# A change to a kernel

A Trainium2 kernel in Tile for eight cores. Each change is traced through the code before it is run; then its result is given, and at the end why.

## The inputs

From the reference program:

~~~python
kernel_name = 'mk_adj_preln_d1_adj_r2_3937d6'
_drawn_inputs = setup_float32
def setup_float32(seed: int=0):
    np.random.seed(seed)
    _w = jnp.asarray
    def _rec_inputs():
        import jax
        import jax.numpy as jnp
        _gk = jax.random.key(0)
        x = 7.22e-05 + 1 * jax.random.normal(jax.random.fold_in(_gk, 1), (8, 2048, 128), jnp.float32)
        _a = jax.random.bernoulli(jax.random.fold_in(_gk, 2), 0.000976562, (2048, 2048))
        _a = jnp.logical_or(_a, jnp.swapaxes(_a, -1, -2))
        _a = jnp.logical_or(_a, jnp.eye(2048, dtype=bool))
        _af = _a.astype(jnp.float32)
        _af = _af * jax.random.uniform(jax.random.fold_in(_gk, 3), (2048, 2048), jnp.float32, 0.05, 0.119748)
        adj = _af
        return (x, adj)
    x, adj = _rec_inputs()
    def _L0_gnn_setup():
        import jax, jax.numpy as jnp
        import numpy as np
        B, N, F_IN, F_OUT = (8, 2048, 128, 128)
        key = jax.random.key(0)
        k1, k2, k3 = jax.random.split(key, 3)
        H = jax.random.normal(k1, (B, N, F_IN), dtype=jnp.float32)
        W = jax.random.normal(k2, (F_IN, F_OUT), dtype=jnp.float32) * (1.0 / np.sqrt(F_IN))
        A = jax.random.normal(k3, (N, N), dtype=jnp.float32) * (1.414 * np.sqrt(2.0 / (N + N)))
        return {'H': H, 'W': W, 'A': A}
    _L0_gnn_all = _L0_gnn_setup()
    _L0_gnn_in = {k: v for k, v in _L0_gnn_all.items() if k in ('W',)}
    del _L0_gnn_all
    return {'x': x, 'adj': adj, 'L0_gnn_W': _L0_gnn_in['W']}
def setup_float32(seed=0):
    import zlib
    import numpy as np
    out = dict(_drawn_inputs(seed))
    spreads = {}
    factors = {}
    for name, (base, spread) in spreads.items():
        noise = np.random.default_rng([zlib.crc32(name.encode()), seed]).standard_normal(out[name].shape)
        drawn = base * np.exp(spread * noise) if base else spread * noise
        out[name] = jnp.asarray(drawn.astype(out[name].dtype))
    for name, factor in factors.items():
        out[name] = (out[name] * factor).astype(out[name].dtype)
    return out
def setup_inputs():
    return {k: jnp.asarray(v).astype(jnp.bfloat16) for k, v in setup_float32(0).items()}
~~~

## The kernel

This version passes the check below.

~~~python
from concourse import bass, mybir
from concourse.libnrt import ArmIdentity, get_dma_mask_from_physical
from concourse.masks import make_identity
F32 = mybir.dt.float32
BF = mybir.dt.bfloat16
ALU = mybir.AluOpType
ACT = mybir.ActivationFunctionType
AX = mybir.AxisListType
ET = mybir.EngineType
B, N, F = 8, 2048, 128
NR = 8
NB = N // NR
T = 16
EPS = 1e-5
N_ARMS = 512
WARM1 = 24
WARM2 = 6
TINY = 1e-37
def input_shard_spec():
    return {"x": (None, ("core_a", "core_b", "hbm"), None)}
def _chip_of(arm):
    base = arm.logical - arm.logical % 8
    first = arm.pa.phys - arm.pa.pnc
    chip = {}
    for k in range(N_ARMS):
        a = ArmIdentity(k, n=N_ARMS)
        if base <= a.logical < base + 8 and a.node_id_4 == arm.node_id_4:
            chip[a.logical - base] = a.pa
    assert len(chip) == 8 and all(p.rid == arm.pa.rid for p in chip.values())
    return chip
def _plan():
    plan = {}
    for k in range(N_ARMS):
        arm = ArmIdentity(k, n=N_ARMS)
        chip = _chip_of(arm)
        masks = {r: get_dma_mask_from_physical(chip[r].phys, chip[0].phys) for r in range(1, NR)}
        plan[arm.logical, arm.node_id_4] = (arm.logical % 8, chip[0], masks)
    return plan
PLAN = _plan()
def kernel(tc, ins, outs):
    nc = tc.nc
    x, adj, W = ins["x"], ins["adj"], ins["L0_gnn_W"]
    out = outs[0]
    from contextlib import ExitStack
    with ExitStack() as st:
        pool = st.enter_context(tc.sbuf_pool(name="sb", bufs=1))
        psp = st.enter_context(tc.psum_pool(name="psp", bufs=8))
        zsp = st.enter_context(tc.sbuf_pool(name="zs", bufs=3))
        def bank():
            return psp.tile([128, 512], F32, name="bank")
        H = [pool.tile([128, T, F], BF, name=f"H{b}") for b in range(B)]
        G = [pool.tile([128, NR, 2 * F], BF, name=f"G{b}") for b in range(B)]
        O = [pool.tile([128, 2 * F], BF, name=f"O{b}") for b in range(B)]
        da = pool.tile([128, T], F32, name="da")
        tcc = st.enter_context(
            tc.collective(
                replica_groups=[list(range(8))],
                shared_outs=[h[:] for h in H] + [g[:] for g in G] + [da[:]],
                sems=20,
            )
        )
        sem_d, sem_lh, sem_lo = tcc.sems[17:20]
        xs = pool.tile([128, B, 2, F], BF, name="xs")
        xf = xs[:].rearrange("p b j f -> p b (j f)")
        xv = x[:, :, :].rearrange("b (p j) f -> p b (j f)", j=2)
        for k in range(2):
            nc.scalar.dma_start(out=xf[:, 2 * k : 2 * k + 2, :], in_=xv[:, 2 * k : 2 * k + 2, :])
        p_sp = nc.sync.partition_id()
        p_dve = nc.vector.partition_id()
        acol = pool.tile([128, T, NB], BF, name="acol")
        arow = [pool.tile([128, N], BF, name=f"arow{i}") for i in range(2)]
        acol_src = adj[:, bass.ds(p_sp * NB, NB)].rearrange("(p t) n -> p t n", t=T)
        for i in range(2):
            nc.sync.dma_start(out=arow[i][:], in_=adj[bass.ds(p_sp * NB + 128 * i, 128), :])
        CUTS = (0, 4, 8, 12, 14, 16)
        for lo, hi in zip(CUTS, CUTS[1:]):
            nc.sync.dma_start(out=acol[:, lo:hi, :], in_=acol_src[:, lo:hi, :])
        nc.sync.dma_start(out=xf[:, 4:8, :], in_=xv[:, 4:8, :])
        w = pool.tile([F, F], BF, name="w")
        nc.sync.dma_start(out=w[:], in_=W[:, :])
        st.enter_context(tc.manual_schedule(engines={ET.DVE, ET.PE, ET.Activation, ET.Pool}))
        ident = pool.tile([128, 128], BF, name="ident")
        make_identity(nc, ident[:])
        ones = pool.tile([128, 128], BF, name="ones")
        nc.vector.memset(ones[:], 1.0)
        junk = pool.tile([128, 256], BF, name="junk")
        nc.vector.memset(junk[:], 0.0)
        def warm(n):
            ps = bank()
            for _ in range(n):
                nc.tensor.matmul(ps[:, 0:NB], ones[:], junk[:], start=True, stop=True)
        epst = pool.tile([128, 1], F32, name="epst")
        nc.vector.memset(epst[:], EPS)
        tiny = pool.tile([128, 1], F32, name="tiny")
        nc.vector.memset(tiny[:], TINY)
        dummy = pool.tile([128, 1], F32, name="dummy")
        nc.scalar.activation(out=dummy[:], in_=epst[:], func=ACT.Sqrt)
        mask = pool.tile([128, 16], F32, name="mask")
        nc.vector.tensor_copy(out=mask[:], in_=ident[:, bass.ds(p_dve * 16, 16)])
        warm(WARM1)
        stt = pool.tile([128, 2 * B, 6], F32, name="stats")
        small = {n: pool.tile([128, 2 * B], F32, name=n) for n in ("ms", "df", "v2", "rs", "nmr")}
        hp = pool.tile([128, B, 2, F], BF, name="hp")
        yn = pool.tile([128, B, 2, F], BF, name="yn")
        def stats(b):
            for j in range(2):
                nc.vector.bn_stats(out=stt[:, 2 * b + j, :], in_=xs[:, b, j, :])
        def moments(b0, b1):
            sl = slice(2 * b0, 2 * b1)
            ms, df, v2, rs, nmr = (small[n][:, sl] for n in ("ms", "df", "v2", "rs", "nmr"))
            q = stt[:, sl, :]
            nc.vector.tensor_tensor(out=df, in0=q[:, :, 1], in1=q[:, :, 4], op=ALU.subtract)
            nc.vector.tensor_tensor(out=v2, in0=q[:, :, 2], in1=q[:, :, 5], op=ALU.add)
            nc.vector.scalar_tensor_tensor(out=df, in0=df, scalar=0.25, in1=df, op0=ALU.mult, op1=ALU.mult)
            nc.vector.tensor_tensor(out=ms, in0=q[:, :, 1], in1=q[:, :, 4], op=ALU.add)
            nc.vector.scalar_tensor_tensor(out=v2, in0=v2, scalar=1.0 / F, in1=df, op0=ALU.mult, op1=ALU.add)
            nc.scalar.activation(out=v2, in_=v2, func=ACT.Sqrt, bias=epst[:])
            nc.vector.reciprocal(out=rs, in_=v2)
            nc.vector.scalar_tensor_tensor(out=nmr, in0=ms, scalar=-0.5, in1=rs, op0=ALU.mult, op1=ALU.mult)
        def norm_act(b):
            for j in range(2):
                k = 2 * b + j
                nc.scalar.activation(
                    out=hp[:, b, j, :], in_=xs[:, b, j, :], func=ACT.Relu,
                    scale=small["rs"][:, k : k + 1], bias=small["nmr"][:, k : k + 1],
                )
        def norm_dve(b0, b1):
            for b in range(b0, b1):
                for j in range(2):
                    k = 2 * b + j
                    nc.vector.tensor_scalar(
                        out=yn[:, b, j, :], in0=xs[:, b, j, :], scalar1=small["rs"][:, k : k + 1],
                        scalar2=small["nmr"][:, k : k + 1], op0=ALU.mult, op1=ALU.add,
                    )
            nc.vector.tensor_scalar(
                out=hp[:, b0:b1, :, :], in0=yn[:, b0:b1, :, :], scalar1=0.0, scalar2=None, op0=ALU.max
            )
        for b in range(4):
            stats(b)
        moments(0, 4)
        norm_dve(0, 2)
        for b in range(2, 4):
            norm_act(b)
        def send_h(b):
            inc = tcc.remote_dma_broadcast_einops(
                H[b][:], hp[:, b, :, :], remote_sem=tcc.sems[b], local_sem=sem_lh,
                repeat="R (q e) j f -> S (R q) (e j) f", sizes={"e": 8, "j": 2},
            )
            tcc.wait_inc(tcc.sems[b], inc, acquire=[H[b][:]])
        send_h(0)
        def half(i):
            return slice(128 * i, 128 * i + 128)
        Sf = pool.tile([128, T * (NB + 1)], BF, name="S")
        S = Sf[:, 0 : T * NB].rearrange("p (t n) -> p t n", n=NB)
        Sdiag = Sf[:, :].rearrange("p (t m) -> p t m", m=NB + 1)[:, :, 0:NB:16]
        banks = [bank() for _ in range(T // 2)]
        def rows(i):
            art = arow[i][:].rearrange("p (m t) -> p m t", t=T)
            for t in range(T):
                c = NB * (t % 2) + 128 * i
                nc.tensor.matmul(
                    banks[t // 2][:, c : c + 128], art[:, :, t], ident[:], start=(i == 0 and t % 2 == 0), stop=False
                )
        def evac(ps, t0, t1, act):
            dst = S[:, t0:t1, :]
            psv = ps.rearrange("p (k n) -> p k n", n=NB)
            if act:
                nc.scalar.activation(out=dst, in_=psv, func=ACT.Relu, scale=0.5)
            else:
                nc.vector.tensor_scalar(out=dst, in0=psv, scalar1=0.5, scalar2=0.0, op0=ALU.mult, op1=ALU.max)
        def cols(c):
            nc.tensor.matmul(banks[c][:], ident[:], acol[:, 2 * c : 2 * c + 2, :], start=False, stop=True)
            if c < T // 2 - 1:
                evac(banks[c][:], 2 * c, 2 * c + 2, c % 2 == 0)
            else:
                for k in range(2):
                    evac(banks[c][:, NB * k : NB * k + NB], 2 * c + k, 2 * c + k + 1, k == 0)
        def degree(c):
            for t in range(2 * c, 2 * c + 2):
                nc.tensor.matmul(dps, ones[:], S[:, t, :], start=(t == 0), stop=(t == T - 1))
        rows(0)
        rows(1)
        dps = bank()[:, 0:NB]
        for c in range(4):
            cols(c)
        degree(0)
        degree(1)
        cols(4)
        cols(5)
        degree(2)
        cols(6)
        degree(3)
        cols(7)
        stats(4)
        stats(5)
        for c in range(4, 8):
            degree(c)
        drec = pool.tile([128, NB], F32, name="drec")
        dsq = pool.tile([128, NB], F32, name="dsq")
        nc.scalar.activation(out=dsq[:], in_=dps, func=ACT.Sqrt, bias=tiny[:])
        dinc = tcc.remote_dma_broadcast_einops(
            da[:], dsq[0:1, :], remote_sem=sem_d, local_sem=sem_lh,
            repeat="R p (q t) -> S (R q p) t", sizes={"t": T, "q": 16},
        )
        tcc.wait_inc(sem_d, dinc, acquire=[da[:]])
        for b in range(1, 4):
            send_h(b)
        warm(WARM2)
        dtm2 = pool.tile([128, T, 16], F32, name="dtm2")
        nc.vector.scalar_tensor_tensor(
            out=dtm2[:], in0=dps.rearrange("p (q t) -> p t q", t=T), scalar=TINY,
            in1=mask[:].unsqueeze(1).to_broadcast([128, T, 16]), op0=ALU.add, op1=ALU.mult,
        )
        nc.vector.tensor_tensor(out=Sdiag, in0=Sdiag, in1=dtm2[:], op=ALU.subtract)
        dl = pool.tile([128, T], F32, name="dl")
        nc.vector.reciprocal(out=dl[:], in_=da[:])
        L = [pool.tile([128, NB], BF, name=f"L{t}") for t in range(T)]
        for t in range(T):
            if t % 3 == 2:
                nc.scalar.activation(out=L[t][:], in_=S[:, t, :], func=ACT.Copy, scale=dl[:, t : t + 1])
            else:
                nc.vector.tensor_scalar(
                    out=L[t][:], in0=S[:, t, :], scalar1=dl[:, t : t + 1], scalar2=None, op0=ALU.mult
                )
        moments(4, 6)
        for b in range(4, 6):
            norm_act(b)
            send_h(b)
        nc.vector.reciprocal(out=drec[:], in_=dsq[:])
        def post(b, z, lo, hi, zs):
            cols_ = slice(2 * lo, 2 * hi)
            nc.vector.scalar_tensor_tensor(
                out=zs[:, cols_], in0=z[:, cols_], scalar=-1.0, in1=drec[:, cols_], op0=ALU.mult, op1=ALU.mult
            )
            y = bank()
            zsv = zs[:, 0 : 2 * hi].rearrange("f (p j) -> f p j", j=2)
            for j in range(2):
                nc.tensor.matmul(y[0:hi, j * F : j * F + F], zsv[:, :, j], w[:], start=True, stop=True)
            nc.vector.scalar_tensor_tensor(
                out=O[b][lo:hi, :], in0=y[lo:hi, 0 : 2 * F], scalar=0.0, in1=xf[lo:hi, b, :],
                op0=ALU.max, op1=ALU.add,
            )
        outv = out[:, :, :].rearrange("b (r p j) f -> b p r (j f)", r=NR, j=2)
        def gather(b, lo, hi, sem, last=False):
            for arm in tc.SwitchCoreId([ET.Pool, ET.SP], n=N_ARMS):
                rank, root, masks = PLAN[arm.logical, arm.node_id_4]
                if rank == 0:
                    nc.sync.dma_start(out=outv[b, lo:hi, 0, :], in_=O[b][lo:hi, :])
                    tcc.wait_inc(sem, sum(m.bit_count() for m in masks.values()), acquire=[G[b][lo:hi, :, :]])
                    nc.sync.dma_start(out=outv[b, lo:hi, 1:, :], in_=G[b][lo:hi, 1:, :])
                else:
                    tcc.remote_dma(
                        G[b][lo:hi, rank, :], O[b][lo:hi, :], remote_sem=sem, local_sem=sem_lo,
                        pid=root.pnc, routing_id=root.rid, dma_engine_mask=masks[rank],
                    )
                    if last:
                        tcc.wait_inc(
                            sem_lo, (B + 1) * masks[rank].bit_count(),
                            acquire_for_writing=[o[:] for o in O], block_collective=True,
                        )
        def zs_tile():
            return zsp.tile([128, NB], BF, name="zs")
        prev = None
        for b in range(B - 1):
            z = bank()
            for t in range(T):
                nc.tensor.matmul(z[:, 0:NB], H[b][:, t, :], L[t][:], start=(t == 0), stop=(t == T - 1))
                if t == 5 and prev is not None:
                    post(b - 1, prev, 0, 128, zs_tile())
                    if b == 1:
                        stats(6)
                        stats(7)
                        moments(6, 8)
                        norm_act(6)
                        norm_act(7)
            if b > 0:
                gather(b - 1, 0, 128, tcc.sems[B + b - 1])
                if b + 5 < B:
                    send_h(b + 5)
            prev = z
        b = B - 1
        zs = zs_tile()
        z = [bank(), bank()]
        for i in range(2):
            for t in range(T):
                nc.tensor.matmul(
                    z[i][:, half(i)], H[b][:, t, :], L[t][:, half(i)], start=(t == 0), stop=(t == T - 1)
                )
                if t == 9:
                    if i == 0:
                        post(b - 1, prev, 0, 128, zs_tile())
                    else:
                        post(b, z[0], 0, 64, zs)
            if i == 0:
                gather(b - 1, 0, 128, tcc.sems[B + b - 1])
        gather(b, 0, 64, tcc.sems[B + b])
        post(b, z[1], 64, 128, zs)
        tcc.wait_inc(
            sem_lh, 9 * nc.gpsimd.remote_dma_broadcast_local_sem_inc,
            acquire_for_writing=[hp[:], dsq[:]], block_collective=True,
        )
        gather(b, 64, 128, tcc.sems[B + b + 1], last=True)
~~~

## The check

Each version is built for the chip and then run in the instruction-level simulator with its race detector on. The run must end, and the outputs must be finite and agree with the reference within bounds. A version can fail by a data race, a semaphore race, a deadlock, NaN or inf, wrong values, a read of memory that it has not written, or a refusal by the build. The simulator fills memory that was never written with NaN and refuses most reads of bytes that still belong to an earlier tile. Tile gives a tile its slot at its first write; tiles of one tag take their slots in the order in which the code first writes them, while other ready work may be reordered; a deadlock over slots is found when the kernel is built.

## Change 1, to the kernel above

~~~diff
--- before.py
+++ after.py
@@ -105,18 +105,32 @@
         def stats(b):
             for j in range(2):
                 nc.vector.bn_stats(out=stt[:, 2 * b + j, :], in_=xs[:, b, j, :])
-        def moments(b0, b1):
+        def moments(b0, b1, eng):
             sl = slice(2 * b0, 2 * b1)
             ms, df, v2, rs, nmr = (small[n][:, sl] for n in ("ms", "df", "v2", "rs", "nmr"))
             q = stt[:, sl, :]
-            nc.vector.tensor_tensor(out=df, in0=q[:, :, 1], in1=q[:, :, 4], op=ALU.subtract)
-            nc.vector.tensor_tensor(out=v2, in0=q[:, :, 2], in1=q[:, :, 5], op=ALU.add)
-            nc.vector.scalar_tensor_tensor(out=df, in0=df, scalar=0.25, in1=df, op0=ALU.mult, op1=ALU.mult)
-            nc.vector.tensor_tensor(out=ms, in0=q[:, :, 1], in1=q[:, :, 4], op=ALU.add)
-            nc.vector.scalar_tensor_tensor(out=v2, in0=v2, scalar=1.0 / F, in1=df, op0=ALU.mult, op1=ALU.add)
-            nc.scalar.activation(out=v2, in_=v2, func=ACT.Sqrt, bias=epst[:])
+            eng.tensor_tensor(out=df, in0=q[:, :, 1], in1=q[:, :, 4], op=ALU.subtract)
+            eng.tensor_tensor(out=v2, in0=q[:, :, 2], in1=q[:, :, 5], op=ALU.add)
+            eng.tensor_tensor(out=df, in0=df, in1=df, op=ALU.mult)
+            eng.tensor_tensor(out=ms, in0=q[:, :, 1], in1=q[:, :, 4], op=ALU.add)
+            if eng is nc.vector:
+                eng.scalar_tensor_tensor(out=v2, in0=v2, scalar=4.0 / F, in1=df, op0=ALU.mult, op1=ALU.add)
+            else:
+                eng.tensor_scalar(out=v2, in0=v2, scalar1=4.0 / F, scalar2=None, op0=ALU.mult)
+                eng.tensor_tensor(out=v2, in0=v2, in1=df, op=ALU.add)
+            nc.scalar.activation(out=v2, in_=v2, func=ACT.Sqrt, bias=epst[:], scale=0.25)
+            return ms, v2, rs, nmr
+        def finish(ms, v2, rs, nmr):
             nc.vector.reciprocal(out=rs, in_=v2)
             nc.vector.scalar_tensor_tensor(out=nmr, in0=ms, scalar=-0.5, in1=rs, op0=ALU.mult, op1=ALU.mult)
+        def norm_pool(b):
+            for j in range(2):
+                k = 2 * b + j
+                nc.gpsimd.tensor_scalar(
+                    out=yn[:, b, j, :], in0=xs[:, b, j, :], scalar1=small["rs"][:, k : k + 1],
+                    scalar2=small["nmr"][:, k : k + 1], op0=ALU.mult, op1=ALU.add,
+                )
+            nc.gpsimd.tensor_scalar(out=hp[:, b, :, :], in0=yn[:, b, :, :], scalar1=0.0, scalar2=None, op0=ALU.max)
         def norm_act(b):
             for j in range(2):
                 k = 2 * b + j
@@ -137,10 +151,9 @@
             )
         for b in range(4):
             stats(b)
-        moments(0, 4)
+        finish(*moments(0, 4, nc.vector))
         norm_dve(0, 2)
-        for b in range(2, 4):
-            norm_act(b)
+        norm_act(2)
         def send_h(b):
             inc = tcc.remote_dma_broadcast_einops(
                 H[b][:], hp[:, b, :, :], remote_sem=tcc.sems[b], local_sem=sem_lh,
@@ -148,15 +161,17 @@
             )
             tcc.wait_inc(tcc.sems[b], inc, acquire=[H[b][:]])
         send_h(0)
+        send_h(1)
+        norm_pool(3)
         def half(i):
             return slice(128 * i, 128 * i + 128)
         Sf = pool.tile([128, T * (NB + 1)], BF, name="S")
         S = Sf[:, 0 : T * NB].rearrange("p (t n) -> p t n", n=NB)
         Sdiag = Sf[:, :].rearrange("p (t m) -> p t m", m=NB + 1)[:, :, 0:NB:16]
         banks = [bank() for _ in range(T // 2)]
-        def rows(i):
+        def rows(i, lo, hi):
             art = arow[i][:].rearrange("p (m t) -> p m t", t=T)
-            for t in range(T):
+            for t in range(lo, hi):
                 c = NB * (t % 2) + 128 * i
                 nc.tensor.matmul(
                     banks[t // 2][:, c : c + 128], art[:, :, t], ident[:], start=(i == 0 and t % 2 == 0), stop=False
@@ -170,19 +185,18 @@
                 nc.vector.tensor_scalar(out=dst, in0=psv, scalar1=0.5, scalar2=0.0, op0=ALU.mult, op1=ALU.max)
         def cols(c):
             nc.tensor.matmul(banks[c][:], ident[:], acol[:, 2 * c : 2 * c + 2, :], start=False, stop=True)
-            if c < T // 2 - 1:
-                evac(banks[c][:], 2 * c, 2 * c + 2, c % 2 == 0)
-            else:
-                for k in range(2):
-                    evac(banks[c][:, NB * k : NB * k + NB], 2 * c + k, 2 * c + k + 1, k == 0)
+            evac(banks[c][:], 2 * c, 2 * c + 2, c % 2 == 0)
         def degree(c):
             for t in range(2 * c, 2 * c + 2):
                 nc.tensor.matmul(dps, ones[:], S[:, t, :], start=(t == 0), stop=(t == T - 1))
-        rows(0)
-        rows(1)
+        rows(0, 0, T)
+        rows(1, 0, 11)
         dps = bank()[:, 0:NB]
-        for c in range(4):
-            cols(c)
+        cols(0)
+        cols(1)
+        rows(1, 11, T)
+        cols(2)
+        cols(3)
         degree(0)
         degree(1)
         cols(4)
@@ -203,8 +217,9 @@
             repeat="R p (q t) -> S (R q p) t", sizes={"t": T, "q": 16},
         )
         tcc.wait_inc(sem_d, dinc, acquire=[da[:]])
-        for b in range(1, 4):
+        for b in range(2, 4):
             send_h(b)
+        late = moments(4, 6, nc.gpsimd)
         warm(WARM2)
         dtm2 = pool.tile([128, T, 16], F32, name="dtm2")
         nc.vector.scalar_tensor_tensor(
@@ -216,16 +231,18 @@
         nc.vector.reciprocal(out=dl[:], in_=da[:])
         L = [pool.tile([128, NB], BF, name=f"L{t}") for t in range(T)]
         for t in range(T):
+            if t == 6:
+                finish(*late)
+                norm_pool(5)
             if t % 3 == 2:
                 nc.scalar.activation(out=L[t][:], in_=S[:, t, :], func=ACT.Copy, scale=dl[:, t : t + 1])
             else:
                 nc.vector.tensor_scalar(
                     out=L[t][:], in0=S[:, t, :], scalar1=dl[:, t : t + 1], scalar2=None, op0=ALU.mult
                 )
-        moments(4, 6)
-        for b in range(4, 6):
-            norm_act(b)
-            send_h(b)
+        norm_act(4)
+        send_h(4)
+        send_h(5)
         nc.vector.reciprocal(out=drec[:], in_=dsq[:])
         def post(b, z, lo, hi, zs):
             cols_ = slice(2 * lo, 2 * hi)
@@ -240,12 +257,12 @@
                 out=O[b][lo:hi, :], in0=y[lo:hi, 0 : 2 * F], scalar=0.0, in1=xf[lo:hi, b, :],
                 op0=ALU.max, op1=ALU.add,
             )
+            nc.scalar.dma_start(out=outv[b, lo:hi, 0, :], in_=O[b][lo:hi, :])
         outv = out[:, :, :].rearrange("b (r p j) f -> b p r (j f)", r=NR, j=2)
         def gather(b, lo, hi, sem, last=False):
             for arm in tc.SwitchCoreId([ET.Pool, ET.SP], n=N_ARMS):
                 rank, root, masks = PLAN[arm.logical, arm.node_id_4]
                 if rank == 0:
-                    nc.sync.dma_start(out=outv[b, lo:hi, 0, :], in_=O[b][lo:hi, :])
                     tcc.wait_inc(sem, sum(m.bit_count() for m in masks.values()), acquire=[G[b][lo:hi, :, :]])
                     nc.sync.dma_start(out=outv[b, lo:hi, 1:, :], in_=G[b][lo:hi, 1:, :])
                 else:
@@ -265,18 +282,21 @@
             z = bank()
             for t in range(T):
                 nc.tensor.matmul(z[:, 0:NB], H[b][:, t, :], L[t][:], start=(t == 0), stop=(t == T - 1))
-                if t == 5 and prev is not None:
+                if t == (15 if b == 1 else 5) and prev is not None:
+                    if b == 2:
+                        norm_act(6)
+                        norm_act(7)
                     post(b - 1, prev, 0, 128, zs_tile())
                     if b == 1:
                         stats(6)
                         stats(7)
-                        moments(6, 8)
-                        norm_act(6)
-                        norm_act(7)
+                        finish(*moments(6, 8, nc.gpsimd))
             if b > 0:
+                if b == 2:
+                    send_h(6)
                 gather(b - 1, 0, 128, tcc.sems[B + b - 1])
-                if b + 5 < B:
-                    send_h(b + 5)
+                if b == 2:
+                    send_h(7)
             prev = z
         b = B - 1
         zs = zs_tile()
~~~

### Trace

1. The hunks, in order.
 - `moments` gains `eng`; the 0.25 factor moves into the Sqrt `scale`. `finish` takes the reciprocal and `nmr`. `norm_pool` is new, writing `yn` and `hp` from Pool.
 - Batch 3 moves from `norm_act` to `norm_pool(3)`; `send_h(1)` moves up.
 - `rows` takes a range; `rows(1, 11, T)` runs after `cols(1)`. The last `evac` is no longer split.
 - The later send loop becomes `range(2, 4)`; `late = moments(4, 6, nc.gpsimd)`; `finish(*late)` and `norm_pool(5)` run at t == 6 of the L loop; batch 4 stays on ACT.
 - `post` issues `nc.scalar.dma_start` to `outv[b, lo:hi, 0, :]` on every core; rank 0's SP copy goes.
 - `post(0)` moves to t == 15; `norm_act(6)` and `norm_act(7)` move to b == 2; `send_h(6)` and `send_h(7)` bracket `gather(1)`.

2. Is the new variance right? Before: v2 = (sum of columns 2 and 5)/F + 0.25·df², then sqrt(v2 + eps). Now v2 = 4/F·sum + df², and ACT computes sqrt(0.25·v2 + eps). The Trainium skill's ScalarE page gives func(scale·in + bias), so eps is not scaled and the value is the same. The Pool branch splits the multiply and add into `tensor_scalar` and `tensor_tensor`, same sum. `ms` still meets −0.5. The algebra agrees.

3. Are the Pool operands legal? `stt`, `small`, `xs`, `yn` and `hp` are all `pool.tile` in SBUF, none in PSUM. The operations are `tensor_tensor` and `tensor_scalar` with [128,1] fp32 scalars; `scalar_tensor_tensor` is kept on the Vector branch. Successive Pool operations read the same partitions that they wrote, so each Q7 core reads its own share, and the tile dependencies are tracked besides. Nothing illegal appears.

4. Who writes each `hp` slice before its send? Slices 0 and 1 come from `norm_dve(0, 2)` before `send_h(0)` and `send_h(1)`. Slice 2 comes from `norm_act(2)`, slice 3 from `norm_pool(3)`, both before the `range(2, 4)` loop. Slice 4 is `norm_act(4)`, slice 5 `norm_pool(5)`, slices 6 and 7 the ACT calls at b == 2, t == 5, before `send_h(6)` at the end of that trip. All eight are covered once. `norm_pool` writes `yn` slices 3 and 5, disjoint from DVE's 0 and 1. `rs` and `nmr` columns 0:8 precede `norm_pool(3)`; columns 8:12 precede `norm_pool(5)`; columns 12:16 are finished in trip 1 before trip 2 reads them.

5. Do the row transposes still precede their `cols`? `rows(0, 0, 16)` starts all eight banks, the start flag falling on even t only. `rows(1, 0, 11)` covers t 0 to 10. `cols(0)` needs t 0, 1 and `cols(1)` needs t 2, 3: present. t 11 to 15 follow, into banks 5, 6 and 7, not yet evacuated. `cols(5)` needs t 10, 11: present. Each piece lands in 128 columns: bank 5, t = 11 gives c = 256 + 128 = 384, to 512. No new start occurs in an open bank, so no partial sum's bits are cleared. `evac` for c = 7 takes 512 columns to `S[:, 14:16, :]` on DVE since 7 % 2 = 1; shape [128, 2, 256] matches.

6. Bank slots: `warm` takes one, `banks` eight, `dps` is the tenth. With eight slots `banks[7]` reuses the warm slot and `dps` needs a slot that one of the `banks` has freed, such as that of `banks[0]`. The first write of `dps` is `degree(0)`, after `cols(0)` and its evacuation in the PE order. The inserted `rows(1, 11, T)` writes existing tiles only. Could PE wait for an evacuation that waits for a later PE operation? The evacuation of bank 0 needs only `cols(0)`, already issued. That closes the slot cycle.

7. Does the L loop hang? DVE reaches `finish(*late)` at t == 6 and waits for ACT's Sqrt, which was emitted before the ACT copy of L[2] and after the `dsq` Sqrt. That Sqrt waits for Pool's moments, which follow the sends of `da`, 2 and 3. Those need `dsq`, `hp[2]` and `hp[3]`, all earlier. Pool's input `stt` 8:12 came from `stats(4)` and `stats(5)`, before `degree(4)`. No edge returns to DVE's t == 6. Even if the receive waits hold Pool, every core has issued the same sends in the same order before each wait.

8. Trip b = 1: `post(0)` runs after t = 15, on z(0); z(1) is complete and held as well, and `y` is written after z(1), matching the order of creation. ACT's DMA waits for `O[0]` on DVE; DVE then does stats 6 and 7, and its reciprocal waits for the Sqrt, which is behind that DMA on ACT. `O[0]` is earlier on DVE, so the chain advances. Pool moments precede `gather(0)`. At b = 2, root may wait in `gather(1)` before `send_h(7)`; the others' `O[1]` needs H[1], not H[7]. No circle across cores.

9. Semaphore totals: eight H sends plus `da` give nine local increments, matching `9 * nc.gpsimd.remote_dma_broadcast_local_sem_inc`. Gathers are 7 + 2 = 9 = B + 1. Each H keeps its own remote semaphore. Unchanged.

10. The moved output copy. `outv` is assigned before the first call of `post`, so the closure resolves. On root, rows r = 0 come from the scalar DMA and r = 1: from `G`; they are disjoint, and `post` runs for exactly the same (b, lo, hi) as `gather`. What of ranks 1 to 7, which now write their own block into r = 0? If `out` were one shared tensor, eight cores would overwrite one another without an order. The printed code passes all the other ranks' results through root's SBUF `G`, and only rank 0 stores them; this points to an `out` of each core's own, of which root's copy is read. The lines defining `out`'s placement are not printed, and no printed line makes it shared. ACT reads `O` through tracked accesses, so the DMA waits for the Vector write.

11. Weighing: arithmetic, sends, banks and counts all close. The riskiest new access is the unconditional store to `outv[b, lo:hi, 0, :]`; `tcc.remote_dma(G[b][lo:hi, rank, :], ...)` with root-only storing of `G` supports private outputs. Should that reading be mistaken, a data race would come first. The forecast is a pass.

Verdict before the run: it passes the check (chance of passing: 77 in 100).

### Result

The version passed the check.

## Why change 1 passed

A near version read memory that it had not written, or went out of bounds:

~~~text
concourse.bass_interp.WorkerFailure: Worker process crashed during simulation: 1 (exit code 1), 2 (exit code 1), 3 (exit code 1), 4 (exit code 1), 5 (exit code 1), 6 (exit code 1), 7 (exit code 1), 8 (exit code 1)
Worker 1 raised RuntimeError: Attempt to read data for sbuf tensor hp_201 (id: 49) accessed memory that's uninitialized
(The other workers' errors are in this exception's `raised`, and on stderr.)
~~~

From that version to this one:

~~~diff
--- before.py
+++ after.py
@@ -293,7 +293,9 @@
                         finish(*moments(6, 8, nc.gpsimd))
             if b > 0:
+                if b == 2:
+                    send_h(6)
                 gather(b - 1, 0, 128, tcc.sems[B + b - 1])
-                if b + 5 < B:
-                    send_h(b + 5)
+                if b == 2:
+                    send_h(7)
             prev = z
         b = B - 1
~~~

The place most easily broken is the `hp` slice of a late batch: `send_h(b)` reads `hp[:, b, :, :]`, and slices 6 and 7 now get their only writes from `norm_act(6)` and `norm_act(7)` at b == 2, t == 5. The line that keeps it right is `if b == 2:` above `send_h(6)`, which stands after the t loop of that same trip; `send_h(7)` follows `gather(1)`.

The near version kept `if b + 5 < B:` with `send_h(b + 5)`. At b = 1 that is `send_h(6)`, one trip before `norm_act(6)`. The send therefore comes earlier in the code than the write it should depend on, and tile dependencies cannot order it after a later write. The message names the tensor, not the slice, and fits this: tensor `hp_201` "accessed memory that's uninitialized". At b = 2 the old expression gives `send_h(7)`, after its writes, so slice 6 alone was early.

The rule is the check's: the simulator refuses most reads of memory never written, here the send's read of `hp`. The order comes from the code.

The pool moments, split `rows` and moved output copy also ran clean, on the simulator only.

On a chip. No chip run of this version is shown, and a pass in the simulator leaves that open.

The trace in hindsight. Step 4 decided it: it lists a writer for each of the eight slices and places `norm_act(6)` and `norm_act(7)` ahead of `send_h(6)` in trip 2.

Step 8's "root may wait in `gather(1)` before `send_h(7)`" is false as to that wait: the root arm's `tcc.wait_inc` only declares a count and holds no engine; the SP store that reads `G` waits. The no-hang conclusion stands.

Step 10 rested on the unprinted placement of `out`, a guess that it is private to each core; the run reported no race from the unconditional store. Step 7's "Even if the receive waits hold Pool" is likewise moot, since those waits are declarations.

To carry over. When a producer such as `norm_act(6)` moves to a later loop trip while its consumer's trip is computed from the loop index, evaluate that index on each trip and confirm each slice is written before its send.
